# A change to a kernel

A Trainium2 kernel in raw Bass. Each change is traced through the code before it is run; then its result is given, and at the end why.

## The inputs

The reference program's inputs, by name, type and shape:

~~~text
x: float32 [4, 256, 256]
fside_BxSxS_0: float32 [4, 256, 256]
cond_512: float32 [4, 64]
L0_cond_w: float32 [256]
L0_cond_u: float32 [256]
L0_ffn_router: float32 [256, 8]
L0_ffn_w_up_gate: float32 [8, 256, 352]
L0_ffn_w_down: float32 [8, 176, 256]
L0_ffn_shared_w_up_gate: float32 [256, 1408]
L0_ffn_shared_w_down: float32 [704, 256]
L1_cond_w: float32 [256]
L1_cond_u: float32 [256]
L1_ffn_W_up: float32 [256, 256]
L1_ffn_W_down: float32 [256, 256]
L1_ffn_W_gate: float32 [8, 256]
L1_ffn_W_expert: float32 [256, 256]
~~~

## The kernel

This version passes the check below. Parts that the changes do not touch are left out, as marked.

~~~python
from contextlib import ExitStack
import concourse.bass as bass
from concourse import mybir
F32 = mybir.dt.float32
BF16 = mybir.dt.bfloat16
U32 = mybir.dt.uint32
ALU = mybir.AluOpType
ACT = mybir.ActivationFunctionType
AX = mybir.AxisListType
P = 128
B, T, C = 4, 256, 256
CH = C // P
NT = B * T // P
TB = T // P
E, CAP = 8, 320
I, J = 176, 704
IA = 112
IB = I - IA
JC = J // P
JR = J - JC * P
SLOTS = E * CAP
SLOT_TILES = (CAP + P - 1) // P
EXP30 = 10686474581524.463
ROUNDS = ((0, 2), (2, 3), (3, 4))
NCHUNK = JC + 1
L1W = CH * (3 * C + E)
SPLIT = 1
TURN_AT = (6, 9, 14)
ROUTE_AT = (6, 9, 14)
RANK_AT = (8, 11, 15)
PLACE_AT = (7, 10, 14)
FETCH_AT = 23
STEPS = 6
STEPS0 = (6, 0, 0, 3, 1, 0, 1, 1, 0, 2, 2, 1, 1, 0, 0, 0, 0, 0, 0)
STEPS1 = (0, 0, 0, 0, 0, 0, 0, 0, 0, 0, 0, 0, 0, 0, 1, 0, 0, 2, 0, 1, 1, 1, 0, 3, 0, 2, 1, 4, 1, 0, 0, 1, 0, 2, 0)
DOWN_BEHIND = (8, 13, 18)
TAKE_BEHIND = (10, 16, 17)
GATE_AT = (0, 5)
SPREAD = {0: 1, 1: 4, 10: 5, 11: 5, 14: 5, 15: 8}
H0_ON_VECTOR = (0, 3)
def adaln_ffn(nc, x_cm, x_tm, k_cm, cond, wu, router, sup, sdn, mup, mdn, l1w, out):
    slots_in = nc.dram_tensor("slots_in", (SLOTS, C), F32).ap()
    slots_out = nc.dram_tensor("slots_out", (SLOTS, C), F32).ap()
    with ExitStack() as ctx:
        def sb(name, shape, dt=F32):
            return ctx.enter_context(nc.sbuf_tensor(name, shape, dt))
        def sem(name):
            return ctx.enter_context(nc.semaphore(name))
        def sems(name, n):
            return [sem(f"{name}{i}") for i in range(n)]
# ... lines 51 to 62 left out
        wu_s = sb("wu_s", [P, 4, CH])
        cond_s = sb("cond_s", [P, B, 64])
        zsum = sb("zsum", [P, B])
        gate_t = sb("gate_t", [P, 3, B])
        halfp = sb("halfp", [P, B])
        oscale = sb("oscale", [P, B])
        ew = sb("ew", [P, 2, 2, CH])
        rise = sb("rise", [P, 2, B, CH])
        gain = sb("gain", [P, 2, B, CH])
        turn = sb("turn", [P, CH, P + E])
        sup_s = sb("sup_s", [P, CH * 2 * J])
        sdn_s = sb("sdn_s", [P, NCHUNK, C])
        mup_s = sb("mup_s", [P, E, CH, 2 * I])
        mdn_s = sb("mdn_s", [IA, E, 2, C])
        ident = sb("ident", [P, P])
        before = sb("before", [P, P], BF16)
        ones = sb("ones", [P, P], BF16)
        iota_e = sb("iota_e", [P, E])
        gate_a = sb("gate_a", [P, 2, CAP])
        hid = sb("hid", [P, 2, NCHUNK, T])
        buf = sb("buf", [P, 2, 5, C])
        bufT = sb("bufT", [P, 2, CH, 2 * CAP])
        hidm = sb("hidm", [IA, 2, 2, SLOT_TILES * P])
        outb = sb("outb", [P, 2, 3, C])
        zero = outb[:].rearrange("p k r d -> p (k r d)")[:, 0:512]
        got = ek[:].rearrange("p b c t -> p (b c t)").rearrange("p (k n d) -> p k n d", k=2, n=TB * 2)
        got2 = ekv[:].rearrange("p b c t -> p (b c t)").rearrange("p (k n d) -> p k n d", k=2, n=TB * 2)
        h1, hid1 = (hid[:, i, 0:2 * CH].rearrange("p (k c) t -> p k c t", k=2) for i in range(2))
        l1_s = htok[:].rearrange("p n d -> p (n d)")[:, 0:L1W]
        lg = sb("lg", [P, NT, E])
        top8 = sb("top8", [P, NT, 8])
        idx8 = sb("idx8", [P, NT, 8], U32)
        eidx = sb("eidx", [P, 2, NT])
        oh = sb("oh", [P, 2, NT, E])
        hot = sb("hot", [P, NT, E], BF16)
# ... lines 98 to 103 left out
        put_at = sb("put_at", [P, 2, NT], U32)
        get_at = sb("get_at", [P, 2, NT], U32)
        dtop = sb("dtop", [P, NT])
        dth = sb("dth", [P, NT])
        cw = sb("cw", [P, 2, NT])
        top1 = sb("top1", [P, B, TB, 8])
        dtop1 = sb("dtop1", [P, B, TB])
        dth1 = sb("dth1", [P, B, TB])
        rw = sb("rw", [P, B, 3, TB])
        def bank(name):
            return ctx.enter_context(nc.psum_tensor(name, [P, 512], F32))
        hb = [bank(f"hb{i}") for i in range(3)] + [bank("dk")]
        dn = [bank(f"dn{i}") for i in range(2)]
        tp = [bank(f"tp{i}") for i in range(2)]
        decay = hb[3][:, 0:2 * B * CH].rearrange("p (l b c) -> p l b c", l=2, b=B)
        shared = [("shared", b, j) for b in range(B) for j in range(NCHUNK)]
        chunks = shared[:(B - 1) * NCHUNK + SPLIT]
        nearly = len(chunks)
        chunks += [("expert", e, j) for e in range(E) for j in range(2)]
        nlate = len(chunks)
        chunks += shared[nearly:]
        nchunks = len(chunks)
        chunk_banks, unit = [], 0
        for kind, _, j in chunks:
            n = 2 if kind == "expert" and j == 0 else 1
            chunk_banks.append([(unit + i) % 3 for i in range(n)])
            unit += n
# ... lines 131 to 139 left out
        def chunk_before(c):
            need = 0
            for b_ in chunk_banks[c]:
                last = max((i for i in range(c) if b_ in chunk_banks[i]), default=-1)
                need = max(need, last + 1)
            return need
        ld_k, ld_x = sems("ld_k", B), sems("ld_x", B)
        ld_small, ld_cond, ld_router = sem("ld_small"), sem("ld_cond"), sem("ld_router")
        ld_sup, ld_sdn, ld_xt = sems("ld_sup", 3), sem("ld_sdn"), sem("ld_xt")
        ld_mup, ld_mdn = sems("ld_mup", E // 2), sem("ld_mdn")
# ... lines 150 to 152 left out
        padded = sem("padded")
# ... lines 154 to 183 left out
        hid_ready = sem("hid_ready")
        sh_ready = sem("sh_ready")
        sh_taken = sem("sh_taken")
# ... lines 187 to 192 left out
        mo_taken = sem("mo_taken")
        written = sems("written", 2)
# ... lines 195 to 206 left out
        ex_taken = sem("ex_taken")
        ex_added = sem("ex_added")
        y_ready = sem("y_ready")
        y_done = sem("y_done")
        stored = sem("stored")
        block = ctx.enter_context(nc.Block())
        def got_of(b, j, i):
            g = got if b < 2 else got2
            return g[:, j, (b % 2) * TB + i]
        def store_expert(sp, e):
            sp.wait_ge(mo_taken, 2 * (e + 1))
            rows = slots_out[e * CAP:(e + 1) * CAP]
            sp.dma_start(rows[0:2 * P].rearrange("(r p) d -> p r d", p=P), outb[:, e % 2, 0:2]).then_inc(written[e % 2], 16)
            sp.dma_start(rows[2 * P:CAP], outb[0:CAP - 2 * P, e % 2, 2]).then_inc(written[e % 2], 16)
        @block.sync
        def _(sp):
            sp.dma_start(wu_s[:], wu).then_inc(ld_small, 16)
            sp.dma_start(cond_s[:], cond.unsqueeze(0).to_broadcast([P, B, 64])).then_inc(ld_cond, 16)
            sp.dma_start(k[:, 0], k_cm[:, 0]).then_inc(ld_k[0], 16)
            sp.dma_start(xc[:, 0], x_cm[:, 0]).then_inc(ld_x[0], 16)
            sp.dma_start(turn[:, 0, P:], router[:, 0]).then_inc(ld_router, 16)
            sp.dma_start(turn[:, 1, 0:E], router[:, 1]).then_inc(ld_router, 16)
            for b in range(1, B):
                sp.dma_start(k[:, b], k_cm[:, b]).then_inc(ld_k[b], 16)
            sp.dma_start(xc[:, 1], x_cm[:, 1]).then_inc(ld_x[1], 16)
            for i, (a, z) in enumerate(((0, 1024), (1024, 2048), (2048, 2 * CH * J))):
                sp.dma_start(sup_s[:, a:z], sup[:, a:z]).then_inc(ld_sup[i], 16)
            sp.dma_start(xc[:, 2], x_cm[:, 2]).then_inc(ld_x[2], 16)
            sp.dma_start(sdn_s[:, 0:JC], sdn[0:JC * P].rearrange("(j p) d -> p j d", p=P)).then_inc(ld_sdn, 16)
            sp.dma_start(sdn_s[0:JR, JC], sdn[JC * P:J]).then_inc(ld_sdn, 16)
            sp.dma_start(xc[:, 3], x_cm[:, 3]).then_inc(ld_x[3], 16)
            sp.dma_start(xt[:], x_tm).then_inc(ld_xt, 16)
            sp.wait_ge(consts, 1)
            for i in range(10):
                sp.dma_start(slots_in[i * 256:(i + 1) * 256].rearrange("(p r) d -> p (r d)", r=2),
                             zero).then_inc(zeroed, 16)
            def load_mup(q):
                sp.dma_start(mup_s[:, 2 * q:2 * q + 2], mup[:, 2 * q:2 * q + 2]).then_inc(ld_mup[q], 16)
            load_mup(0)
            sp.dma_start(mdn_s[:, :, 0], mdn[:, 0:IA].rearrange("e i d -> i e d")).then_inc(ld_mdn, 16)
            sp.dma_start(mdn_s[0:IB, :, 1], mdn[:, IA:I].rearrange("e i d -> i e d")).then_inc(ld_mdn, 16)
            for q in range(1, E // 2):
                load_mup(q)
            def load_pair(q):
                if q >= 2:
                    sp.wait_ge(btp_ready, 3 * (q - 1))
                rows = slots_in[q * 2 * CAP:(q + 1) * 2 * CAP].rearrange("(r p) d -> p r d", p=P)
                sp.dma_start(buf[:, q % 2, 0:2], rows[:, 0:2]).then_inc(ld_head[q], 16)
                sp.dma_start(buf[:, q % 2, 2:], rows[:, 2:]).then_inc(ld_buf[q], 16)
            sp.wait_ge(scattered, 16 * 2 * NT)
            load_pair(0)
            load_pair(1)
            sp.dma_start(l1_s, l1w).then_inc(ld_l1, 16)
            for q in range(E // 2):
                if q + 2 < E // 2:
                    load_pair(q + 2)
                store_expert(sp, 2 * q)
                store_expert(sp, 2 * q + 1)
            for n in range(NT):
                sp.wait_ge(y_done, n + 1)
                sp.dma_start(out[n * P:(n + 1) * P], xt[:, n]).then_inc(stored, 16)
            sp.wait_ge(stored, 16 * NT)
        @block.gpsimd
        def _(pool):
# ... lines 271 to 273 left out
            for e in range(E):
                nc.gpsimd.memset(iota_e[:, e:e + 1], float(e)).then_inc(consts, 1)
            pool.wait_ge(consts, 3 + E)
            nc.gpsimd.affine_select(out=ident[:], in_=ident[:], compare_op=ALU.not_equal, fill=1.0, base=0,
                                    pattern=[[-1, P]], channel_multiplier=1).then_inc(consts, 1)
# ... lines 279 to 284 left out
            def values(b):
                pool.wait_ge(ek_capped, b + 1)
                nc.gpsimd.tensor_tensor(ekv[:, b], ek[:, b], k[:, b], ALU.mult).then_inc(ekv_ready, 1)
            def bonus(l, b):
                n = l * B + b
                pool.wait_ge(capped, n + 1)
                if 2 <= n < B + 2:
                    pool.wait_ge(q0_ready[n - 2], 1)
                elif n >= B + 2:
                    pool.wait_ge(q1_ready, n - 1 - B)
                nc.gpsimd.tensor_tensor(euv[:, n % 2], euk[:, l, b], k[:, b], ALU.mult).then_inc(euv_ready, 1)
            def numerator(l, b):
                n = l * B + b
                pool.wait_ge(euv_ready, n + 1)
                pool.wait_ge(bwd_done, 4 * (n + 1))
                nc.gpsimd.tensor_tensor(euv[:, n % 2], euv[:, n % 2], nf[:], ALU.add).then_inc(num_ready[n], 1)
            def gate_h0(b):
                pool.wait_ge(num_ready[b], 1)
                pool.wait_ge(den_ready, CH * (b + 1))
                nc.gpsimd.tensor_tensor(euv[:, b % 2], euv[:, b % 2], euk[:, 0, b], ALU.mult).then_inc(q0_ready[b], 1)
                pool.wait_ge(q0_ready[b], 1)
                pool.wait_ge(gate_ready, b + 1)
                nc.gpsimd.tensor_tensor(xc[:, b], xc[:, b], euv[:, b % 2], ALU.mult).then_inc(h0_ready[b], 1)
            def scatter(n):
                for j in range(2):
                    nc.gpsimd.indirect_dma_start(
                        out=slots_in, out_offset=bass.IndirectOffsetOnAxis(ap=put_at[:, j, n:n + 1], axis=0),
                        in_=htok[:, n], in_offset=None, bounds_check=SLOTS - 1, oob_is_err=False).then_inc(scattered, 16)
            spread = [0]
            def scatter_behind(step):
                while spread[0] < SPREAD.get(step, 0):
                    for r, (b0, b1) in enumerate(ROUNDS):
                        if spread[0] == b0 * TB:
                            if r == 0:
                                pool.wait_ge(zeroed, 160)
                            pool.wait_ge(put_ready, r + 1)
                            pool.wait_ge(htok_ready, b1 * TB)
                    scatter(spread[0])
                    spread[0] += 1
            values(0)
            bonus(0, 0)
            values(1)
            pads = (hid[JR:P, :, JC], sdn_s[JR:P, JC], hidm[IB:IA, :, 1], mdn_s[IB:IA, :, 1], hidm[0:IB, :, 1, CAP:], hidm[:, :, 0, CAP:])
            pool.wait_ge(ekv_ready, 2)
            for i, pad in enumerate(pads):
                nc.gpsimd.memset(pad, 0.0).then_inc(padded, 1)
                pool.wait_ge(padded, i + 1)
            for b in range(B):
                if b not in H0_ON_VECTOR:
                    numerator(0, b)
                    scatter_behind(4 * b)
                    gate_h0(b)
                    scatter_behind(4 * b + 1)
                if b + 1 < B:
                    bonus(0, b + 1)
                    scatter_behind(4 * b + 2)
                if b + 2 < B:
                    values(b + 2)
                    scatter_behind(4 * b + 3)
            scatter_behind(4 * B - 1)
            for b in range(B):
                bonus(1, b)
                numerator(1, b)
            pool.wait_ge(written[0], 32 * (E // 2))
            pool.wait_ge(written[1], 32 * (E // 2))
            pool.wait_ge(q1_ready, B)
            pool.wait_ge(routed, 1)
            for b in range(B):
                for i in range(TB):
                    for j in range(2):
                        nc.gpsimd.indirect_dma_start(
                            out=got_of(b, j, i), out_offset=None, in_=slots_out,
                            in_offset=bass.IndirectOffsetOnAxis(ap=get_at[:, j, b * TB + i:b * TB + i + 1], axis=0)).then_inc(gathered[b], 16)
            for b in range(1, B - 1):
                for i in range(TB):
                    n = b * TB + i
                    pool.wait_ge(ex_taken, n + 1)
                    nc.gpsimd.tensor_tensor(xt[:, n], nf[:, i], xt[:, n], ALU.add).then_inc(ex_added, 1)
        @block.scalar
        def _(act):
            act.wait_ge(ld_small, 16)
            nc.scalar.activation(ew[:, 0], wu_s[:, 0:2], ACT.Exp).then_inc(exp_done, 1)
            act.wait_ge(exp_done, 1)
            nc.scalar.activation(ew[:, 1], ew[:, 0], ACT.Exp, scale=-1.0).then_inc(exp_done, 1)
            act.wait_ge(vec, 1)
            nc.scalar.activation(gate_t[:, 0], zsum[:], ACT.Exp, scale=-1.0).then_inc(exp_done, 1)
            def exp_k(b):
                act.wait_ge(ld_k[b], 16)
                nc.scalar.activation(ek[:, b], k[:, b], ACT.Exp).then_inc(ek_done, 1)
            def exp_uk(l, b):
                for c in range(CH):
                    nc.scalar.activation(euk[:, l, b, c], k[:, b, c], ACT.Exp, bias=wu_s[:, 2 + l, c:c + 1]).then_inc(euk_done, 1)
            def gate_x(b):
                act.wait_ge(ld_x[b], 16)
                nc.scalar.activation(xc[:, b], xc[:, b], ACT.Tanh, scale=0.5).then_inc(tanh_done, 1)
                act.wait_ge(tanh_done, b + 1)
                if b == 0:
                    act.wait_ge(oscale_ready, 1)
                nc.scalar.activation(xc[:, b], xc[:, b], ACT.Identity, bias=oscale[:, b:b + 1], scale=oscale[:, b:b + 1]).then_inc(gate_ready, 1)
            def scale_fwd(l, b, part):
                fwd, dst = ((df, gd), (nf, gn))[part]
                for c in range(CH):
                    n = 4 * (l * B + b) + CH * part + c + 1
                    act.wait_ge(fwd_done, n)
                    if n > 4:
                        act.wait_ge(bwd_done, n - 4)
                    nc.scalar.activation(dst[:, c, 0:T - 1], fwd[:, c, 0:T - 1], ACT.Copy,
                                         scale=gain[:, l, b, c:c + 1]).then_inc(scaled, 1)
            def scales(c):
                for l, b, step in plan[c]:
                    if step < 2:
                        scale_fwd(l, b, step)
            exp_k(0)
            exp_uk(0, 0)
            act.wait_ge(gain_ready, 1)
            scale_fwd(0, 0, 0)
            exp_k(1)
# ... lines 402 to 411 left out
            def turned(b):
                act.wait_ge(htp_ready, b + 1)
                for i in range(TB):
                    rows = tp[i][:, 0:2 * (P + E)].rearrange("p (c d) -> p c d", d=P + E)[:, :, 0:P]
                    nc.scalar.copy(htok[:, b * TB + i].rearrange("p (c d) -> p c d", d=P), rows).then_inc(htok_ready, 1)
                for i in range(TB):
                    nc.scalar.copy(lg[:, b * TB + i], tp[i][:, P:P + E]).then_inc(lg_ready, 1)
            def silu(c):
                act.wait_ge(up_ready, c + 1)
                if c >= 2:
                    act.wait_ge(hid_ready, c - 1)
                bank0 = hb[chunk_banks[c][0]]
                kind, _, j = chunks[c]
                if kind == "shared":
                    if j < JC:
                        src, dst = bank0[:, 0:T], gate_a[:, c % 2, 0:T]
                    else:
                        src, dst = bank0[P - JR:P, 0:T], gate_a[0:JR, c % 2, 0:T]
                elif j == 0:
                    src, dst = bank0[0:IA, 0:CAP], gate_a[0:IA, c % 2]
                else:
                    src, dst = bank0[P - IB:P, 0:CAP], gate_a[0:IB, c % 2]
                nc.scalar.activation(dst, src, ACT.Silu).then_inc(silu_ready, 1)
            def take_bufT(t):
                q, i = divmod(t, 3)
                act.wait_ge(btp_ready, t + 1)
                n = min(2, 5 - 2 * i)
                dst = bufT[:, q % 2, :, 2 * i * P:(2 * i + n) * P]
                src = tp[t % 2][:, 0:n * CH * P].rearrange("p (c s) -> p c s", c=CH)
                nc.scalar.copy(dst, src).then_inc(bufT_ready, 1)
            def take_out(e):
                if e >= 2:
                    act.wait_ge(written[e % 2], 32 * (e // 2))
                act.wait_ge(mo_ready, 2 * e + 1)
                nc.scalar.copy(outb[:, e % 2, 0:2], dn[0][:].rearrange("p (r d) -> p r d", r=2)).then_inc(mo_taken, 1)
                act.wait_ge(mo_ready, 2 * e + 2)
                nc.scalar.copy(outb[0:CAP - 2 * P, e % 2, 2], dn[1][0:CAP - 2 * P, 0:C]).then_inc(mo_taken, 1)
            turned(0)
            for c in range(nearly):
                if c in TURN_AT:
                    turned(1 + TURN_AT.index(c))
                scales(c)
                silu(c)
                if c in GATE_AT:
                    gate_x(2 + GATE_AT.index(c))
                for r, (b0, b1) in enumerate(ROUNDS):
                    if c == ROUTE_AT[r]:
                        act.wait_ge(dtop_ready, r + 1)
                        nc.scalar.activation(dth[:, b0 * TB:b1 * TB], dtop[:, b0 * TB:b1 * TB], ACT.Tanh, scale=0.5).then_inc(dth_ready, 1)
            for t in range(3):
                take_bufT(t)
            for e in range(E + 1):
                turned_pair = e % 2 == 0 and e + 2 < E
                t = 3 * (e // 2 + 1)
                if e < E:
# ... lines 467 to 480 left out
            def tanh_x1(b):
                act.wait_ge(x1T_ready, b + 1)
                if b >= 2:
                    act.wait_ge(ex_ready, b - 1)
                nc.scalar.activation(h1[:, b % 2], tp[b % 2][:].rearrange("p (c t) -> p c t", c=CH), ACT.Tanh, scale=0.5).then_inc(tanh1_done, 1)
            tanh_x1(0)
            for b in range(B):
                act.wait_ge(up1_ready, b + 1)
                if b >= 2:
                    act.wait_ge(y_ready, TB * (b - 1))
                nc.scalar.activation(hid1[:, b % 2], hb[b % 2][:].rearrange("p (c t) -> p c t", c=CH), ACT.Relu).then_inc(hid1_ready, 1)
                if b + 1 < B:
                    tanh_x1(b + 1)
                act.wait_ge(dtop1_ready, b + 1)
                nc.scalar.activation(dth1[:, b], dtop1[:, b], ACT.Tanh, scale=0.5).then_inc(dth1_ready, 1)
                if 1 <= b < B - 1:
                    act.wait_ge(rw_ready, b + 1)
                    for i in range(TB):
                        if b >= 2:
                            act.wait_ge(ex_added, (b - 2) * TB + i + 1)
                        nc.scalar.activation(nf[:, i], hb[2 + i][:, 0:C], ACT.Copy, scale=rw[:, b, 2, i:i + 1]).then_inc(ex_taken, 1)
        @block.vector
        def _(v):
            ticks = [0]
            def tick(ins):
                ticks[0] += 1
                ins.then_inc(vec, 1)
                return ticks[0]
            def after(n):
                v.wait_ge(vec, n)
# ... lines 511 to 519 left out
            nc.vector.scalar_tensor_tensor(out=gain[:], in0=decay, scalar=1.0, in1=rise[:],
                                           op0=ALU.add, op1=ALU.mult).then_inc(gain_ready, 1)
            nc.vector.tensor_scalar(oscale[:], gate_t[:, 2], 0.1, 0.4, ALU.mult, ALU.add).then_inc(oscale_ready, 1)
            def forward(src, fwd, l, b):
                for c in range(CH):
                    d = decay[:, l, b, c:c + 1].to_broadcast([P, T])
                    nc.vector.tensor_tensor_scan(fwd[:, c], d, src[:, b, c], 0.0, ALU.mult, ALU.add).then_inc(fwd_done, 1)
            def backward(both, gained, l, b, first):
                for c in range(CH):
                    v.wait_ge(scaled, first + c)
                    d = decay[:, l, b, c:c + 1].to_broadcast([P, T - 1])
                    nc.vector.tensor_tensor_scan(rev(both[:, c, 0:T - 1]), d, rev(gained[:, c, 0:T - 1]), both[:, c, T - 1:T],
                                                 ALU.mult, ALU.add).then_inc(bwd_done, 1)
            def cap_ek(b):
                v.wait_ge(ek_done, b + 1)
                nc.vector.tensor_scalar(ek[:, b], ek[:, b], EXP30, None, ALU.min).then_inc(ek_capped, 1)
            def cap_euk(l, b):
                v.wait_ge(euk_done, CH * (l * B + b + 1))
                nc.vector.tensor_scalar(euk[:, l, b], euk[:, l, b], EXP30, None, ALU.min).then_inc(capped, 1)
            def wkv(l, b, step):
# ... lines 540 to 567 left out
                else:
                    for c in range(CH):
                        nc.vector.reciprocal(eu[:, c], eu[:, c]).then_inc(den_ready, 1)
                    if l == 0 and b in H0_ON_VECTOR:
                        v.wait_ge(bwd_done, 4 * (n + 1))
                        nc.vector.tensor_tensor(euv[:, n % 2], euv[:, n % 2], nf[:], ALU.add).then_inc(num_ready[n], 1)
                        v.wait_ge(num_ready[n], 1)
                        v.wait_ge(den_ready, CH * (n + 1))
                        nc.vector.tensor_tensor(euv[:, n % 2], euv[:, n % 2], eu, ALU.mult).then_inc(q0_ready[b], 1)
                        v.wait_ge(q0_ready[b], 1)
                        v.wait_ge(gate_ready, b + 1)
                        nc.vector.tensor_tensor(xc[:, b], xc[:, b], euv[:, n % 2], ALU.mult).then_inc(h0_ready[b], 1)
                    if l == 1:
                        v.wait_ge(den_ready, CH * (n + 1))
                        v.wait_ge(num_ready[n], 1)
                        nc.vector.scalar_tensor_tensor(out=eu, in0=euv[:, n % 2], scalar=oscale[:, b:b + 1],
                                                       in1=eu, op0=ALU.mult, op1=ALU.mult).then_inc(q1_ready, 1)
                        v.wait_ge(q1_ready, b + 1)
            def hidden(c):
                v.wait_ge(silu_ready, c + 1)
                banks = [hb[i] for i in chunk_banks[c]]
                kind, b, j = chunks[c]
                if kind == "shared":
                    if b >= 2:
                        v.wait_ge(sh_ready, b - 1)
                    if j < JC:
                        up, g, dst = banks[0][:, T:2 * T], gate_a[:, c % 2, 0:T], hid[:, b % 2, j]
                    else:
                        up, g, dst = banks[0][0:JR, 0:T], gate_a[0:JR, c % 2, 0:T], hid[0:JR, b % 2, j]
                else:
                    e = b
                    if e >= 2:
                        v.wait_ge(mo_ready, 2 * (e - 1))
                    if j == 0:
                        up, g, dst = banks[1][0:IA, 0:CAP], gate_a[0:IA, c % 2], hidm[:, e % 2, 0, 0:CAP]
                    else:
                        up, g, dst = banks[0][0:IB, 0:CAP], gate_a[0:IB, c % 2], hidm[0:IB, e % 2, 1, 0:CAP]
                nc.vector.tensor_tensor(dst, up, g, ALU.mult).then_inc(hid_ready, 1)
            def take_shared(b):
                v.wait_ge(sh_ready, b + 1)
                if b == 0:
                    v.wait_ge(ld_xt, 16)
                t = xt[:, b * TB:(b + 1) * TB]
                nc.vector.tensor_tensor(t, dn[b % 2][:].rearrange("p (n d) -> p n d", n=TB), t, ALU.add).then_inc(sh_taken, 1)
            def route(r):
                b0, b1 = ROUNDS[r]
                s = slice(b0 * TB, b1 * TB)
                n = (b1 - b0) * TB
                if r == 0:
                    v.wait_ge(consts, 7 + E)
                for i in range(s.start, s.stop):
                    v.wait_ge(lg_ready, i + 1)
                    last = tick(nc.vector.max(top8[:, i], lg[:, i]))
                after(last)
                for i in range(s.start, s.stop):
                    last = tick(nc.vector.max_index(idx8[:, i], top8[:, i], lg[:, i]))
                nc.vector.tensor_tensor(dtop[:, s], top8[:, s, 0], top8[:, s, 1], ALU.subtract).then_inc(dtop_ready, 1)
                after(last)
                after(tick(nc.vector.tensor_copy(eidx[:, :, s], idx8[:, s, 0:2].rearrange("p n j -> p j n"))))
                iota = iota_e[:].unsqueeze(1).to_broadcast([P, n, E])
                for j in range(2):
                    last = tick(nc.vector.tensor_tensor(oh[:, j, s], eidx[:, j, s].unsqueeze(2).to_broadcast([P, n, E]), iota, ALU.is_equal))
                after(last)
                nc.vector.tensor_tensor(hot[:, s], oh[:, 0, s], oh[:, 1, s], ALU.add).then_inc(hot_ready, 1)
            def place(r):
                b0, b1 = ROUNDS[r]
# ... lines 634 to 642 left out
                after(tick(nc.vector.tensor_scalar(over[:, :, s], pos[:, :, s], float(CAP), float(2 * SLOTS), ALU.is_ge, ALU.mult)))
                nc.vector.tensor_tensor(put_at[:, :, s], slot[:, :, s], over[:, :, s], ALU.add).then_inc(put_ready, 1)
            def fetch():
                tick(nc.vector.tensor_scalar(posc[:], pos[:], float(CAP - 1), None, ALU.min))
                after(tick(nc.vector.tensor_scalar(valid[:], pos[:], float(CAP), None, ALU.is_lt)))
                tick(nc.vector.scalar_tensor_tensor(out=get_at[:], in0=eidx[:], scalar=float(CAP), in1=posc[:],
                                                    op0=ALU.mult, op1=ALU.add))
                v.wait_ge(dth_ready, len(ROUNDS))
                tick(nc.vector.tensor_scalar(cw[:, 0], dth[:], 0.5, 0.5, ALU.mult, ALU.add))
                after(tick(nc.vector.tensor_scalar(cw[:, 1], dth[:], -0.5, 0.5, ALU.mult, ALU.add)))
                nc.vector.tensor_tensor(cw[:], cw[:], valid[:], ALU.mult).then_inc(routed, 1)
            for step in range(STEPS):
                wkv(0, 0, step)
# ... lines 656 to 679 left out
            def combine(b):
                v.wait_ge(gathered[b], 16 * 2 * TB)
                if b == 0:
                    v.wait_ge(routed, 1)
                v.wait_ge(sh_taken, b + 1)
                for i in range(TB):
                    n_ = b * TB + i
# ... lines 687 to 689 left out
                for i in range(TB):
                    n_ = b * TB + i
                    nc.vector.scalar_tensor_tensor(out=xt[:, n_], in0=got_of(b, 1, i), scalar=cw[:, 1, n_:n_ + 1],
                                                   in1=xt[:, n_], op0=ALU.mult, op1=ALU.add).then_inc(x1_ready, 1)
            def gate_x1(b):
                v.wait_ge(tanh1_done, b + 1)
                for c in range(CH):
                    nc.vector.scalar_tensor_tensor(out=h1[:, b % 2, c], in0=h1[:, b % 2, c], scalar=1.0, in1=euk[:, 1, b, c],
                                                   op0=ALU.add, op1=ALU.mult).then_inc(h1_gated, 1)
            combine(0)
            gate_x1(0)
            combine(1)
            take_shared(B - 1)
            for b in range(B):
# ... lines 704 to 712 left out
                after(tick(nc.vector.tensor_scalar(rw[:, b, 1], dth1[:, b], -0.5, 0.5, ALU.mult, ALU.add)))
                nc.vector.tensor_tensor(rw[:, b, 2], rw[:, b, 0], rw[:, b, 1], ALU.add).then_inc(rw_ready, 1)
                if b == 0:
                    combine(b + 2)
                direct = b in (0, B - 1)
                if direct:
                    v.wait_ge(rw_ready, b + 1)
                    for i in range(TB):
                        n_ = b * TB + i
                        v.wait_ge(x1_ready, n_ + 1)
                        nc.vector.scalar_tensor_tensor(out=xt[:, n_], in0=hb[2 + i][:, 0:C], scalar=rw[:, b, 2, i:i + 1],
                                                       in1=xt[:, n_], op0=ALU.mult, op1=ALU.add).then_inc(ex_taken, 1)
                if 1 <= b < B - 2:
                    combine(b + 2)
                for i in range(TB):
# ... lines 728 to 732 left out
                    v.wait_ge(y_ready, n_ + 1)
                    nc.vector.tensor_tensor(xt[:, n_], dn[i][:, 0:C], xt[:, n_], ALU.add).then_inc(y_done, 1)
        @block.tensor
        def _(pe):
            def mm(dst, w, m, first, last):
                return nc.tensor.matmul(dst, w, m, start=first, stop=last)
            def turn_rows(b):
# ... lines 740 to 745 left out
                for i in range(TB):
                    for c in range(CH):
                        at = c * P
                        last = nc.tensor.matmul(tp[i][:, at:at + P + E], xc[:, b, c, i * P:(i + 1) * P], turn[:, c],
                                                start=c == 0, stop=c == CH - 1, skip_group_check=True)
                last.then_inc(htp_ready, 1)
            def shared_up(u):
                _, b, j = chunks[u]
                if b == 0 and j % 2 == 0:
                    pe.wait_ge(ld_sup[j // 2], 16)
                if chunk_before(u):
                    pe.wait_ge(hid_ready, chunk_before(u))
                bank_ = hb[chunk_banks[u][0]]
                for half in range(2 if j < JC else 1):
                    for c in range(CH):
                        wcols = 2 * P if j < JC else 2 * JR
                        at = j * CH * 2 * P + c * wcols + half * P
                        last = mm(bank_[:, half * T:half * T + T], sup_s[:, at:at + P], xc[:, b, c], c == 0, c == CH - 1)
                last.then_inc(up_ready, 1)
            def shared_down(b, tiles=range(TB)):
                if b == 0:
                    pe.wait_ge(ld_sdn, 32)
                    pe.wait_ge(padded, 6)
                last_chunk = chunks.index(("shared", b, JC))
                pe.wait_ge(hid_ready, last_chunk)
                if b >= 2:
                    pe.wait_ge(sh_taken, b - 1)
                if b == B - 1:
                    pe.wait_ge(mo_taken, 2 * E)
                for i in tiles:
                    for j in range(NCHUNK):
                        if j == JC and i == 0:
                            pe.wait_ge(hid_ready, last_chunk + 1)
                        last = mm(dn[b % 2][:, i * C:(i + 1) * C], hid[:, b % 2, j, i * P:(i + 1) * P], sdn_s[:, j],
                                  j == 0, j == NCHUNK - 1)
                if i == TB - 1:
                    last.then_inc(sh_ready, 1)
            def ranks(r):
                b0, b1 = ROUNDS[r]
                n0, n1 = b0 * TB, b1 * TB
                pe.wait_ge(hot_ready, r + 1)
                pe.wait_ge(lg_ready, b1 * TB)
                mm(tp[0][:, n0 * E:n1 * E], before[:], hot[:, n0:n1], True, n1 == 1)
                for n in range(n1 - 1):
                    lo = max(n + 1, n0)
                    last = mm(tp[0][:, lo * E:n1 * E], ones[:], hot[:, n:n + 1].to_broadcast([P, n1 - lo, E]), False, n == n1 - 2)
                last.then_inc(pos_ready, 1)
            pe.wait_ge(consts, 7 + E)
# ... lines 794 to 818 left out
            def expert_up(e):
                pe.wait_ge(ld_mup[e // 2], 16)
                pe.wait_ge(bufT_ready, 3 * (e // 2) + 2 + e % 2)
                for j in range(2):
                    u = nearly + 2 * e + j
                    pe.wait_ge(hid_ready, chunk_before(u))
                    for half in range(2 - j):
                        at, m = (half * IA, IA) if j == 0 else (2 * IA, 2 * IB)
                        for c in range(CH):
                            last = mm(hb[chunk_banks[u][half]][0:m, 0:CAP], mup_s[:, e, c, at:at + m],
                                      bufT[:, (e // 2) % 2, c, (e % 2) * CAP:(e % 2 + 1) * CAP], c == 0, c == CH - 1)
                    last.then_inc(up_ready, 1)
            def expert_down(e):
                if e == 0:
                    pe.wait_ge(sh_taken, B - 1)
                    pe.wait_ge(ld_mdn, 32)
                pe.wait_ge(hid_ready, nearly + 2 * e + 2)
                for r in range(SLOT_TILES):
                    if e >= 1 and r != 1:
                        pe.wait_ge(mo_taken, 2 * (e - 1) + (1 if r == 0 else 2))
                    for j in range(2):
                        last = mm(dn[r // 2][:, (r % 2) * C:(r % 2 + 1) * C], hidm[:, e % 2, j, r * P:(r + 1) * P],
                                  mdn_s[:, e, j], j == 0, j == 1)
                    if r >= 1:
                        last.then_inc(mo_ready, 1)
            for t in range(3):
                slots_T(t)
            for e in range(E + 1):
                turned_pair = e % 2 == 0 and e + 2 < E
                t = 3 * (e // 2 + 1)
                if e < E:
                    expert_up(e)
                if turned_pair:
                    slots_T(t)
                    slots_T(t + 1)
                if e % 2 == 1 and e + 1 < E:
                    slots_T(3 * (e + 1) // 2 + 2)
                if e >= 1:
# ... lines 857 to 860 left out
            def turn_x1(b):
                if b >= 2:
                    pe.wait_ge(tanh1_done, b - 1)
                for i in range(TB):
                    pe.wait_ge(x1_ready, b * TB + i + 1)
                    for c in range(CH):
                        last = nc.tensor.transpose(tp[b % 2][:, c * T + i * P:c * T + (i + 1) * P], xt[:, b * TB + i, c * P:(c + 1) * P], ident[:])
                last.then_inc(x1T_ready, 1)
# ... lines 869 to 871 left out
            for b in range(B):
# ... lines 873 to 893 left out
                else:
                    pe.wait_ge(sh_taken, B)
                pe.wait_ge(hid1_ready, b + 1)
                for i in range(TB):
# ... lines 898 to 901 left out
def rev(a):
    return a[:, ::-1]
def _lay_out(x, fside_BxSxS_0, cond_512, L0_cond_w, L0_cond_u, L0_ffn_router, L0_ffn_w_up_gate, L0_ffn_w_down,
# ... lines 905 to 907 left out
    def channels(a):
        return a.transpose(2, 0, 1).reshape(CH, P, B, T).transpose(1, 2, 0, 3)
    def rows(w):
        return w.reshape(CH, P, -1).transpose(1, 0, 2)
    g, u = L0_ffn_shared_w_up_gate[:, :J], L0_ffn_shared_w_up_gate[:, J:]
# ... lines 913 to 931 left out
def kernel(**inputs):
    import numpy as np
    import concourse.bacc as bacc
    from concourse.bass_utils import run_bass_kernel_spmd
    arrays = {n: np.ascontiguousarray(a) for n, a in _lay_out(**{n: np.asarray(a) for n, a in inputs.items()}).items()}
    nc = bacc.Bacc("TRN2", target_bir_lowering=False, num_devices=1)
    args = {n: nc.dram_tensor(n, a.shape, F32, kind="ExternalInput").ap() for n, a in arrays.items()}
    out = nc.dram_tensor("out", (B * T, C), F32, kind="ExternalOutput").ap()
    adaln_ffn(nc, **args, out=out)
    r = run_bass_kernel_spmd(nc, [arrays], core_ids=[0])
    return r.results[0]["out"].reshape(B, T, C)
~~~

## The check

Each version is built for the chip and then run in the instruction-level simulator with its race detector on. The run must end, and the outputs must be finite and agree with the reference within bounds. A version can fail by a data race, a semaphore race, a deadlock, NaN or inf, wrong values, a read of memory that it has not written, or a refusal by the build. The simulator fills memory that was never written with NaN and refuses most reads of bytes that still belong to an earlier tile.

## Change 1, to the kernel above

~~~diff
--- before.py
+++ after.py
@@ -72,17 +72,20 @@
         turn = sb("turn", [P, CH, P + E])
         sup_s = sb("sup_s", [P, CH * 2 * J])
         sdn_s = sb("sdn_s", [P, NCHUNK, C])
+        tail = sb("tail", [P, 2, P])
         mup_s = sb("mup_s", [P, E, CH, 2 * I])
-        mdn_s = sb("mdn_s", [IA, E, 2, C])
+        mdn_s = sb("mdn_s", [IA, E, C])
+        mdn_t = sb("mdn_t", [P, E, C])
         ident = sb("ident", [P, P])
         before = sb("before", [P, P], BF16)
         ones = sb("ones", [P, P], BF16)
         iota_e = sb("iota_e", [P, E])
         gate_a = sb("gate_a", [P, 2, CAP])
-        hid = sb("hid", [P, 2, NCHUNK, T])
+        hid = sb("hid", [P, 2, JC, T])
         buf = sb("buf", [P, 2, 5, C])
         bufT = sb("bufT", [P, 2, CH, 2 * CAP])
-        hidm = sb("hidm", [IA, 2, 2, SLOT_TILES * P])
+        hidm = sb("hidm", [IA, 2, SLOT_TILES * P])
+        hidt = sb("hidt", [P, 2, 2 * P])
         outb = sb("outb", [P, 2, 3, C])
         zero = outb[:].rearrange("p k r d -> p (k r d)")[:, 0:512]
         got = ek[:].rearrange("p b c t -> p (b c t)").rearrange("p (k n d) -> p k n d", k=2, n=TB * 2)
@@ -113,7 +116,8 @@
         def bank(name):
             return ctx.enter_context(nc.psum_tensor(name, [P, 512], F32))
         hb = [bank(f"hb{i}") for i in range(3)] + [bank("dk")]
-        dn = [bank(f"dn{i}") for i in range(2)]
+        dnn = ctx.enter_context(nc.psum_tensor("dn", [P, 2, 512], F32))
+        dn = [dnn[:, i] for i in range(2)]
         tp = [bank(f"tp{i}") for i in range(2)]
         decay = hb[3][:, 0:2 * B * CH].rearrange("p (l b c) -> p l b c", l=2, b=B)
         shared = [("shared", b, j) for b in range(B) for j in range(NCHUNK)]
@@ -233,7 +237,8 @@
                 sp.dma_start(sup_s[:, a:z], sup[:, a:z]).then_inc(ld_sup[i], 16)
             sp.dma_start(xc[:, 2], x_cm[:, 2]).then_inc(ld_x[2], 16)
             sp.dma_start(sdn_s[:, 0:JC], sdn[0:JC * P].rearrange("(j p) d -> p j d", p=P)).then_inc(ld_sdn, 16)
-            sp.dma_start(sdn_s[0:JR, JC], sdn[JC * P:J]).then_inc(ld_sdn, 16)
+            for at in (0, JR):
+                sp.dma_start(sdn_s[at:at + JR, JC], sdn[JC * P:J]).then_inc(ld_sdn, 16)
             sp.dma_start(xc[:, 3], x_cm[:, 3]).then_inc(ld_x[3], 16)
             sp.dma_start(xt[:], x_tm).then_inc(ld_xt, 16)
             sp.wait_ge(consts, 1)
@@ -243,8 +248,9 @@
             def load_mup(q):
                 sp.dma_start(mup_s[:, 2 * q:2 * q + 2], mup[:, 2 * q:2 * q + 2]).then_inc(ld_mup[q], 16)
             load_mup(0)
-            sp.dma_start(mdn_s[:, :, 0], mdn[:, 0:IA].rearrange("e i d -> i e d")).then_inc(ld_mdn, 16)
-            sp.dma_start(mdn_s[0:IB, :, 1], mdn[:, IA:I].rearrange("e i d -> i e d")).then_inc(ld_mdn, 16)
+            sp.dma_start(mdn_s[:], mdn[:, 0:IA].rearrange("e i d -> i e d")).then_inc(ld_mdn, 16)
+            for at in (0, IB):
+                sp.dma_start(mdn_t[at:at + IB], mdn[:, IA:I].rearrange("e i d -> i e d")).then_inc(ld_mdn, 16)
             for q in range(1, E // 2):
                 load_mup(q)
             def load_pair(q):
@@ -324,7 +330,7 @@
             values(0)
             bonus(0, 0)
             values(1)
-            pads = (hid[JR:P, :, JC], sdn_s[JR:P, JC], hidm[IB:IA, :, 1], mdn_s[IB:IA, :, 1], hidm[0:IB, :, 1, CAP:], hidm[:, :, 0, CAP:])
+            pads = (hidt[IB:P, :, CAP - 2 * P:P], hidm[:, :, CAP:])
             pool.wait_ge(ekv_ready, 2)
             for i, pad in enumerate(pads):
                 nc.gpsimd.memset(pad, 0.0).then_inc(padded, 1)
@@ -593,22 +599,31 @@
                     if j < JC:
                         up, g, dst = banks[0][:, T:2 * T], gate_a[:, c % 2, 0:T], hid[:, b % 2, j]
                     else:
-                        up, g, dst = banks[0][0:JR, 0:T], gate_a[0:JR, c % 2, 0:T], hid[0:JR, b % 2, j]
+                        halves = ((0, 0, P), (JR, P, T))
+                        src, to = (banks[0][0:JR], gate_a[0:JR, c % 2]), tail[:, b % 2]
                 else:
                     e = b
                     if e >= 2:
                         v.wait_ge(mo_ready, 2 * (e - 1))
                     if j == 0:
-                        up, g, dst = banks[1][0:IA, 0:CAP], gate_a[0:IA, c % 2], hidm[:, e % 2, 0, 0:CAP]
+                        up, g, dst = banks[1][0:IA, 0:CAP], gate_a[0:IA, c % 2], hidm[:, e % 2, 0:CAP]
                     else:
-                        up, g, dst = banks[0][0:IB, 0:CAP], gate_a[0:IB, c % 2], hidm[0:IB, e % 2, 1, 0:CAP]
-                nc.vector.tensor_tensor(dst, up, g, ALU.mult).then_inc(hid_ready, 1)
+                        halves = ((0, 0, 2 * P), (IB, 2 * P, CAP))
+                        src, to = (banks[0][0:IB], gate_a[0:IB, c % 2]), hidt[:, e % 2]
+                if j < (JC if kind == "shared" else 1):
+                    nc.vector.tensor_tensor(dst, up, g, ALU.mult).then_inc(hid_ready, 1)
+                else:
+                    for at, a, z in halves:
+                        last = nc.vector.tensor_tensor(to[at:at + JR, 0:z - a], src[0][:, a:z], src[1][:, a:z], ALU.mult)
+                        if at == 0:
+                            tick(last)
+                    last.then_inc(hid_ready, 1)
             def take_shared(b):
                 v.wait_ge(sh_ready, b + 1)
                 if b == 0:
                     v.wait_ge(ld_xt, 16)
                 t = xt[:, b * TB:(b + 1) * TB]
-                nc.vector.tensor_tensor(t, dn[b % 2][:].rearrange("p (n d) -> p n d", n=TB), t, ALU.add).then_inc(sh_taken, 1)
+                nc.vector.tensor_tensor(t, dnn[:, :, 0:C], t, ALU.add).then_inc(sh_taken, 1)
             def route(r):
                 b0, b1 = ROUNDS[r]
                 s = slice(b0 * TB, b1 * TB)
@@ -764,21 +779,20 @@
                 last.then_inc(up_ready, 1)
             def shared_down(b, tiles=range(TB)):
                 if b == 0:
-                    pe.wait_ge(ld_sdn, 32)
-                    pe.wait_ge(padded, 6)
+                    pe.wait_ge(ld_sdn, 48)
                 last_chunk = chunks.index(("shared", b, JC))
                 pe.wait_ge(hid_ready, last_chunk)
-                if b >= 2:
-                    pe.wait_ge(sh_taken, b - 1)
-                if b == B - 1:
+                if 1 <= b < B - 1:
+                    pe.wait_ge(sh_taken, b)
+                elif b == B - 1:
                     pe.wait_ge(mo_taken, 2 * E)
                 for i in tiles:
-                    for j in range(NCHUNK):
-                        if j == JC and i == 0:
-                            pe.wait_ge(hid_ready, last_chunk + 1)
-                        last = mm(dn[b % 2][:, i * C:(i + 1) * C], hid[:, b % 2, j, i * P:(i + 1) * P], sdn_s[:, j],
-                                  j == 0, j == NCHUNK - 1)
-                if i == TB - 1:
+                    for j in range(JC):
+                        mm(dn[i][:, 0:C], hid[:, b % 2, j, i * P:(i + 1) * P], sdn_s[:, j], j == 0, False)
+                if tiles[-1] == TB - 1:
+                    pe.wait_ge(hid_ready, last_chunk + 1)
+                    for i in range(TB):
+                        last = mm(dn[i][:, 0:C], tail[i * JR:(i + 1) * JR, b % 2], sdn_s[i * JR:(i + 1) * JR, JC], False, True)
                     last.then_inc(sh_ready, 1)
             def ranks(r):
                 b0, b1 = ROUNDS[r]
@@ -831,14 +845,18 @@
             def expert_down(e):
                 if e == 0:
                     pe.wait_ge(sh_taken, B - 1)
-                    pe.wait_ge(ld_mdn, 32)
+                    pe.wait_ge(ld_mdn, 48)
+                    pe.wait_ge(padded, 2)
                 pe.wait_ge(hid_ready, nearly + 2 * e + 2)
+                if e >= 1:
+                    pe.wait_ge(mo_taken, 2 * e)
                 for r in range(SLOT_TILES):
-                    if e >= 1 and r != 1:
-                        pe.wait_ge(mo_taken, 2 * (e - 1) + (1 if r == 0 else 2))
-                    for j in range(2):
-                        last = mm(dn[r // 2][:, (r % 2) * C:(r % 2 + 1) * C], hidm[:, e % 2, j, r * P:(r + 1) * P],
-                                  mdn_s[:, e, j], j == 0, j == 1)
+                    nc.tensor.matmul(dn[r // 2][:, (r % 2) * C:(r % 2 + 1) * C], hidm[:, e % 2, r * P:(r + 1) * P], mdn_s[:, e],
+                                     start=r != 1, stop=False, skip_group_check=True)
+                for r in range(SLOT_TILES):
+                    row, at = (r // 2) * IB, (r % 2) * P
+                    last = nc.tensor.matmul(dn[r // 2][:, (r % 2) * C:(r % 2 + 1) * C], hidt[row:row + IB, e % 2, at:at + P],
+                                            mdn_t[row:row + IB, e], start=False, stop=True, skip_group_check=True)
                     if r >= 1:
                         last.then_inc(mo_ready, 1)
             for t in range(3):
~~~

### Trace

1. The hunks in order.
   - SBUF: new `tail` [P,2,P]; `mdn_s` becomes [IA,E,C], with new `mdn_t` [P,E,C]; `hid` drops from 6 to 5 chunks; `hidm` loses its j axis; new `hidt` [P,2,2P].
   - PSUM: `dnn` [P,2,512] replaces two bank tensors; `dn[i]` becomes a view.
   - sync: the tail rows of `sdn` are loaded twice, and so are the tail rows of `mdn`. `ld_sdn` and `ld_mdn` each reach 48.
   - gpsimd: `pads` drops from six to two.
   - vector: `hidden` splits tail chunks into two multiplies, the first ticking `vec`, the second incrementing `hid_ready`. `take_shared` reads both banks.
   - tensor: `shared_down` uses `dn[i]`, with tail matmuls of K=64. `expert_down` runs all mains, then all tails, with new flags and waits.

2. Constants: JC = 5, JR = 704-640 = 64, NCHUNK = 6, IA = 112, IB = 64, CAP = 320, SLOT_TILES = 3, nearly = 19.
   SBUF change per partition: `tail` +1024, `hid` -2048, `hidm` 6144 to 3072, `hidt` +2048, and `mdn` 16384 to 8192+8192. The net is -2048 bytes. PSUM: 4 + 2 + 2 = 8 banks, as before.
   The aliases `h1, hid1` take `hid[:, i, 0:4]`, which still fits inside five chunks.

3. Do the loads cover what is read? `sdn_s[:, 0:JC]` is one DMA, and rows 0:64 and 64:128 of chunk JC are two more: 3*16 = 48, and `pe.wait_ge(ld_sdn, 48)` matches. For `ld_mdn`: `mdn_s[:]`, `mdn_t[0:64]` and `mdn_t[64:128]` give 48, matched again. The rearranged source is [64,8,256], equal to `mdn_t[at:at+IB]`. Both waits are for the whole count, so no partial completion can meet them.

4. Shared tail data. c=5 (b=0, j=5): halves (0,0,128) and (64,128,256). The first writes `tail[0:64, 0, 0:128]` from `banks[0][0:64, 0:128]` and the gate; the second writes `tail[64:128, 0, 0:128]` from tokens 128:256. The reader for i=0 takes `tail[0:64]` with `sdn_s[0:64, 5]`, and for i=1 `tail[64:128]` with `sdn_s[64:128, 5]`. Both operands start at the same partition and hold the proper tokens and weights. Nothing unwritten is read, so losing the old pads on `hid` and `sdn_s` costs nothing.

5. Expert tail data. halves (0,0,256) and (64,256,320) write `hidt[0:64,e%2,0:256]` and `hidt[64:128,e%2,0:64]`. JR serves as the height here and equals IB. Readers: r=0 has row 0, at 0; r=1 row 0, at 128; r=2 row 64, at 0, columns 0:128. Of these last, 64:128 come from the pad `hidt[64:128, :, 64:128]`. `hidm` r=2 reads 256:384, where 320:384 is the second pad. `padded` reaches 2, and expert e=0 waits for 2.

6. Are the split multiplies legal on VectorE? One input is PSUM at partition 0, the other SBUF at partition 0, the output SBUF at partition 0 or 64. There is one PSUM input and one SBUF input, so the rule about two SBUF inputs in different quadrants is not touched.

7. Does `hid_ready` cover the first half, which increments only `vec`? PE waits for `hid_ready` and then reads `tail[0:64]`; nobody waits for that tick. The Trainium skill's VectorE page says an instruction whose output starts in another quadrant than the last SBUF output is held until every earlier Vector instruction has finished. The first half ends with W = quadrant 0 and the second writes quadrant 2, so the second starts after the first has finished. Its increment, on the later compute instruction of the same engine, covers both. The same order protects the bank and `gate_a` against the next matmul and silu. This is an order of completion, not of issue alone. It remains the least explicitly guarded access. The extra ticks are counted in `ticks`, so `after(n)` stays exact; ScalarE's `vec >= 1` is met by the early tick.

8. Accumulation in `shared_down`. For b=0: five mains in `dn[0]` starting at j=0, five in `dn[1]`, then tail i=0 and tail i=1, no start. Two groups are open at once; are they in one bank? No: `dnn[:,0]` and `dnn[:,1]` are 2 KiB apart. The tails use row tiles 0 and 64 and write different banks, so the row-tile collision does not arise. Main i=1 uses all rows and overlaps tail i=1's rows, in program order.

9. Accumulation in `expert_down`. r=0 starts `dn[0]` and clears the bank's bits. r=1, start=False, columns 256:512: bits clear, so it overwrites. r=2 starts `dn[1]`. Tails then add. Had r=1 started, r=0's bits would have been cleared and its tail would overwrite; `start=r != 1` avoids this. Tail r=1 is in `dn[0]` and tail r=2, row 64, in `dn[1]`. `mo_ready` rises at r=1 with `dn[0]` complete, so ScalarE reads it while PE writes only `dn[1]`.

10. Bank reuse. Down(1) waits for `sh_taken` 1, down(2) for 2, expert e=0 for 3, down(3) for `mo_taken` 16. Expert e waits for `mo_taken` 2e: e=1 waits 2, e=7 waits 14, so both copies of e-1 are done. `take_shared` reads [P,2,256] over both banks only after `sh_ready`. The layer-1 branch shows `pe.wait_ge(sh_taken, B)`; its condition is left out.

11. Do the earlier waits form a cycle? TAKE_BEHIND = (10,16,17), DOWN_BEHIND = (8,13,18); the schedule's own lines are left out. Taken by name, down(1) after chunk 13 needs take(0) behind chunk 10, and hidden(10) needs earlier up work, not down(1). Down(2) after chunk 18 needs take(1) behind 16. Take(2) behind 17 needs down(2), whose largest count is 18, given by hidden(17). For experts, r=2 already needed `mo_taken` 2e, and take_out(e-1) needs only `mo_ready` up to 2e. No cycle appears.

12. SBUF reuse: `tail[:, b%2]` for b=2 waits `sh_ready` 1, raised by the last tail of down(0). `hidt`, `hidm` for e=2 wait `mo_ready` 2, raised by the r=2 tail of e=0; e=7 waits 12, the end of e=5. With split `tiles`, only the call ending at tile 1 runs the tails and increments, so `sh_ready` rises once per b.

13. Weighing. Layout, counts, flags and bank reuse all agree. The riskiest new access is PE's read of `tail[0:64]` and `hidt[0:64]` behind the second half's increment. It is closed by `last.then_inc(hid_ready, 1)` on the later instruction. Smaller doubt lies in how the builder places K=64 operands at partition 64, which the hardware allows. The forecast is that it passes.

Verdict before the run: it passes the check (chance of passing: 77 in 100).

### Result

The version passed the check. It also gave the right result on a Trainium2 chip.

## Why change 1 passed

A near version failed with a data race:

~~~text
PsumBankConflict: PSUM bank conflict (core 0): DVE READ(dn) and the earlier PE WRITE(dn) both use PSUM bank 4, partitions 0-31, and nothing orders them: the earlier instruction is PE instruction #91 and engine DVE is only synchronized with PE instructions through #78.
Prior Instruction I-1453 :  PE Matmult out=[dt.float32@dn_set+256:[[1024, 128], [1, 256]]] in=[dt.float32@sdn_s_set+1024:[[1536, 128], [1, 256]], dt.float32@hid_set+2304:[[2560, 128], [1, 128]]] start_tensor_calc=False stop_tensor_calc=False tile_size=(128, 128) tile_position=(0, 0) 
[cut]
~~~

From that version to this one (the hunks that bear on the fault; 7 others are left out):

~~~diff
--- before.py
+++ after.py
@@ -625,5 +624,5 @@
                     v.wait_ge(ld_xt, 16)
                 t = xt[:, b * TB:(b + 1) * TB]
-                nc.vector.tensor_tensor(t, dnn[:, :, (b % 2) * C:(b % 2 + 1) * C], t, ALU.add).then_inc(sh_taken, 1)
+                nc.vector.tensor_tensor(t, dnn[:, :, 0:C], t, ALU.add).then_inc(sh_taken, 1)
             def route(r):
                 b0, b1 = ROUNDS[r]
@@ -784,16 +783,15 @@
                 last_chunk = chunks.index(("shared", b, JC))
                 pe.wait_ge(hid_ready, last_chunk)
-                if b >= 2:
-                    pe.wait_ge(sh_taken, b - 1)
-                if b == B - 1:
+                if 1 <= b < B - 1:
+                    pe.wait_ge(sh_taken, b)
+                elif b == B - 1:
                     pe.wait_ge(mo_taken, 2 * E)
-                half = slice((b % 2) * C, (b % 2 + 1) * C)
                 for i in tiles:
                     for j in range(JC):
-                        mm(dn[i][:, half], hid[:, b % 2, j, i * P:(i + 1) * P], sdn_s[:, j], j == 0, False)
+                        mm(dn[i][:, 0:C], hid[:, b % 2, j, i * P:(i + 1) * P], sdn_s[:, j], j == 0, False)
                 if tiles[-1] == TB - 1:
                     pe.wait_ge(hid_ready, last_chunk + 1)
                     for i in range(TB):
-                        last = mm(dn[i][:, half], tail[i * JR:(i + 1) * JR, b % 2], sdn_s[i * JR:(i + 1) * JR, JC], False, True)
+                        last = mm(dn[i][:, 0:C], tail[i * JR:(i + 1) * JR, b % 2], sdn_s[i * JR:(i + 1) * JR, JC], False, True)
                     last.then_inc(sh_ready, 1)
             def ranks(r):
~~~

The riskiest new fact is that each shared block now uses both `dn` banks. `take_shared(0)` reads both through `dnn[:, :, 0:C]`, and `shared_down(1)` writes both. The kernel before the change gave blocks 0 and 1 separate banks (`dn[b % 2]`), so a wait from b=2 on was enough there. Here `if 1 <= b < B - 1: pe.wait_ge(sh_taken, b)` makes block 1 wait for 1 and block 2 for 2; `expert_down(0)` waits for 3.

The near version split blocks by column half, `(b % 2) * C`, and kept `if b >= 2: pe.wait_ge(sh_taken, b - 1)`, so block 1 had no wait on `sh_taken`. Its message shows a PE write at `dn_set+256`, with `hid_set+2304` = 1280 + 4*256 and `sdn_s_set+1024` = 4*256: b=1, j=4, i=0, in bank 4. The DVE read is `take_shared(0)`, of columns 0:256 of the same bank: `take_shared(1)` waits for `sh_ready` 2, which is raised only after this write.

The deciding rule is from the message and the Trainium skill's page on PSUM: two engines must be ordered per bank and quadrant, and disjoint columns still collide. On trn2 that raises `PSUM_COLLISION`. This version ran right on the chip; the near version on a chip is not run.

The trace in hindsight. The forecast was right. Step 10 decided it: it lists `sh_taken` 1 for block 1, 2 for block 2 and 3 for expert 0, over both banks. One detail of step 11 is false: `take_out(e-1)` does not need only `mo_ready`, since from the third expert on it also waits for `written`; those stores need earlier copies and, behind `load_pair` on SP's queue, `btp_ready` counts that PE reaches early enough, so no cycle follows. Step 13 ranked the read of `tail[0:64]` as riskiest, while the near version's run points to the bank reuse that step 10 had closed. Step 11 took the order of takes and downs from the names `TAKE_BEHIND` and `DOWN_BEHIND`, with the scheduling lines left out; the pass settles that no deadlock arises. The pass also settles that the build takes the K=64 operands at partition 64. Step 7 cites the held-instruction model for VectorE; the right chip result agrees with it but does not prove it.

To carry over. When a change makes successive blocks share PSUM banks that were separate, recount from which block the writer must wait for the reader, per bank and quadrant, since different column halves do not separate two engines.
